# A change to a kernel

A Trainium2 kernel in raw Bass. Each change is traced through the code before it is run; then its result is given, and at the end why.

## The inputs

The reference program's inputs, by name, type and shape:

~~~text
x: float32 [10000, 512]
src: int32 [2500]
dst: int32 [2500]
edge_attr_8: float32 [2500, 8]
edge_weight: float32 [2500]
node_vec: float32 [10000]
L0_gnn_ln_g: float32 [512]
L0_gnn_ln_b: float32 [512]
L0_gnn_Wq: float32 [512, 512]
L0_gnn_bq: float32 [512]
L0_gnn_Wk: float32 [512, 512]
L0_gnn_bk: float32 [512]
L0_gnn_Wv: float32 [512, 512]
L0_gnn_bv: float32 [512]
L0_gnn_W1: float32 [512, 512]
L0_gnn_b1: float32 [512]
L0_gnn_W2: float32 [512, 512]
L0_gnn_b2: float32 [512]
L1_gnn_W0_1: float32 [512, 512]
L1_gnn_W1_1: float32 [512, 512]
L1_gnn_b1: float32 [512]
L1_gnn_W0_2: float32 [512, 512]
L1_gnn_W1_2: float32 [512, 512]
L1_gnn_b2: float32 [512]
~~~

## The kernel

This version passes the check below. Parts that the changes do not touch are left out, as marked.

~~~python
from contextlib import ExitStack
import concourse.bass as bass
from concourse import mybir
ALU = mybir.AluOpType
ACT = mybir.ActivationFunctionType
AX = mybir.AxisListType
F32 = mybir.dt.float32
F32R = mybir.dt.float32r
BF16 = mybir.dt.bfloat16
I32 = mybir.dt.int32
P = 128
D = 512
# ... lines 13 to 15 left out
T = 125
# ... lines 17 to 25 left out
TDST, TDIAG, THIRD = range(3)
# ... lines 27 to 51 left out
def build(nc, x, src, dst, attr, ew, node_vec, ln_g, ln_b, wq, bq, wk, bk, wv, bv, w1, b1, w2, b2,
# ... lines 53 to 57 left out
    SLOTS = ET * P
    FREE = (N - 2 * E) // P
    REST = N - E
# ... lines 61 to 73 left out
    neigh = dram("neigh", (SLOTS, 2 * D), F32)
    neigh1 = dram("neigh1", (SLOTS, D), F32)
# ... lines 76 to 81 left out
    def holder(stack):
        def sb(name, shape, dt=F32):
            return stack.enter_context(nc.sbuf_tensor(name, shape, dt))
        def ps(name, shape=(P, D)):
            return stack.enter_context(nc.psum_tensor(name, list(shape), F32))
        return sb, ps
    part_sems = []
    def sem(name):
        part_sems.append(nc.alloc_semaphore(name))
        return part_sems[-1]
# ... lines 92 to 95 left out
    def sems(name, n=2):
        return [sem(f"{name}_buf{i}") for i in range(n)]
# ... lines 98 to 105 left out
    def transpose_tile(bank, rows, ident, m=T):
        for k in range(KC):
            last = nc.tensor.transpose(bank[:, P * k:P * k + m], rows[0:m, P * k:P * (k + 1)], ident[0:m, 0:m])
# ... lines 109 to 118 left out
    with whole:
# ... lines 120 to 125 left out
        def edge_w(name):
            return [edge_weights.enter_context(nc.sbuf_tensor(f"{name}_{p}", [P, KC, D], F32R, side="right")) for p in ("hi", "lo")]
# ... lines 128 to 134 left out
        neigh_b = sb("neigh_b", [P, 2 * D])
        node_of = sb("node_of", [P, MID], I32)
        ones, before = sb("ones", [P, P]), sb("before", [P, P])
        with ExitStack() as ph:
# ... lines 139 to 148 left out
            p_far, p_blank = sem("p_far"), sem("p_blank")
# ... lines 150 to 158 left out
            p_place = sem("p_place")
            p_stats, p_aggr, p_dev, p_rec, p_xh = sem("p_stats"), sem("p_aggr"), sem("p_dev"), sem("p_rec"), sem("p_xh")
            p_t, p_hi, p_lo = sem("p_t"), sem("p_hi"), sem("p_lo")
            p_mm = [sem(f"p_mm_{n}") for n in "qkv"]
            p_q, p_k, p_v, p_qk, p_sc, p_row = sem("p_q"), sem("p_k"), sem("p_v"), sem("p_qk"), sem("p_sc"), sem("p_row")
            p_rank = [sem("p_rank_src"), sem("p_rank_dst")]
            CE = 5
            node_i, place_i = sb("node_i", [P, NC], I32), sb("place_i", [P, NC], I32)
            c_made, c_pos, c_list = sem("c_made"), sem("c_pos"), sem("c_list")
# ... lines 168 to 170 left out
            def project_gpsimd(pool, ahead):
                bound = {"N": pool.to_reg(N - 1), "E": pool.to_reg(E - 1)}
                def fetch(a):
                    b4, n = a.buf(4), a.use(4)
                    if not a.early(4):
                        pool.wait_ge(p_xh, a.t - 3)
                        pool.wait_ge(got_x[0][b4], 16 * n)
                        pool.wait_ge(got_x[1][b4], 16 * n)
                    for j in range(2):
                        alone(pool)
                        pool.indirect_dma_start(xg[j][b4][:, :], None, x,
                                                bass.IndirectOffsetOnAxis(ap=edge_i[:, j, a.t:a.t + 1], axis=0),
                                                bounds_check=bound["N"], oob_is_err=False).then_inc(got_x[j][b4], 16)
# ... lines 184 to 189 left out
                def send_row(a):
                    b, b4 = a.buf(), a.buf(4)
                    pool.wait_ge(p_row, a.t + 1)
                    alone(pool)
                    pool.indirect_dma_start(by_src, bass.IndirectOffsetOnAxis(ap=rank_i[:, a.t:a.t + 1], axis=0), row[b][:, :], None,
                                            bounds_check=bound["E"], oob_is_err=False).then_inc(sent_row[b4], 16)
# ... lines 196 to 203 left out
                def send_places(first, end):
                    for t in range(first, end):
                        alone(pool)
                        pool.indirect_dma_start(order, bass.IndirectOffsetOnAxis(ap=place_i[:, t:t + 1], axis=0), node_i[:, t:t + 1], None,
# ... lines 208 to 214 left out
                for b4 in range(4):
                    pool.wait_ge(sent_row[b4], 16 * (ET // 4))
                pool.wait_ge(c_list, 16 * NC)
            def project_scalar(act, ahead):
                def high(a):
# ... lines 220 to 223 left out
                    nc.scalar.activation(hi[0][b][:, :, 0:T], chunks(tp[0][:, :]), ACT.Copy)
                    nc.scalar.activation(hi[1][b][:, :, 0:T], chunks(tp[1][:, :]), ACT.Copy).then_inc(p_hi, 1)
# ... lines 226 to 231 left out
                def rank(a, j):
                    if not a.early(1):
                        act.wait_ge(p_rank[j], a.t)
                    nc.scalar.activation(waste[:, j, :], key_row[:, j, :], ACT.Sign, scale=-1.0,
                                         bias=key_col[:, j, bass.ds(a.t, 1)],
                                         accum_out=sums[:, j, bass.ds(a.t, 1)]).then_inc(p_rank[j], 1)
# ... lines 238 to 255 left out
            def project_vector(dve, ahead):
                def stats(a):
                    b, b4, n = a.buf(), a.buf(4), a.use(4)
                    for j in range(2):
                        dve.wait_ge(got_x[j][b4], 16 * n + 16)
                        nc.vector.bn_stats(st[b][:, j, :], xg[j][b4][0:T, :]).then_inc(p_stats, 1)
# ... lines 262 to 272 left out
                def norm(a):
                    b, b4 = a.buf(), a.buf(4)
# ... lines 275 to 277 left out
                    for j in range(2):
                        last = nc.vector.tensor_scalar(xh[j][b][:, :], xg[j][b4][0:T, :], mv[b][:, j, 0:1], rs[b][:, j, 1:2],
# ... lines 280 to 288 left out
                def place(a):
                    dve.wait_ge(p_rank[0], a.t + 1)
                    nc.vector.tensor_scalar(rank_i[0:T, a.t:a.t + 1], sums[:, 0, bass.ds(a.t, 1)], float(E - 1), 0.5, ALU.add, ALU.mult)\
# ... lines 292 to 302 left out
                def v_rows(a):
# ... lines 304 to 310 left out
                    nc.vector.tensor_scalar(row[b][0:T, RANKB:RANKB + 1], sums[:, 1, bass.ds(a.t, 1)], float(E - 1), 0.5, ALU.add, ALU.mult)
                    nc.vector.tensor_copy(row[b][0:T, SRC:EW + 1], edge_f[:, :, bass.ds(a.t, 1)].rearrange("p j o -> p (j o)"))
                def scores(a):
                    b = a.buf()
                    dve.wait_ge(p_qk, a.t + 1)
                    nc.vector.tensor_reduce(score[b][:, :], qk[b][:, :].rearrange("p (h d) -> p h d", h=H), axis=AX.X, op=ALU.add)\
                        .then_inc(p_sc, 1)
                def weigh(a):
                    b = a.buf()
                    dve.wait_ge(p_sc, a.t + 1)
                    nc.vector.scalar_tensor_tensor(row[b][0:T, WS:WS + H], score[b][:, :], SCALE,
                                                   attr_s[:, bass.ds(a.t, 1), :].rearrange("p o h -> p (o h)"),
# ... lines 323 to 377 left out
            with ExitStack() as ph0:
# ... lines 379 to 386 left out
                vec_in, vec_done = sem("vec_in"), sem("vec_done")
# ... lines 388 to 397 left out
                c_lane, c_end, c_one, c_count = (sem(f"c_{n}") for n in ("lane", "end", "one", "count"))
                c_f, c_run, c_tot, c_shift, c_off = (sem(f"c_{n}") for n in ("f", "run", "tot", "shift", "off"))
# ... lines 400 to 403 left out
                small_in, rows_in, edge_in, norm_in = sem("small_in"), sem("rows_in"), sem("edge_in"), sem("norm_in")
                bias_in = sem("bias_in")
                made, ident0, ident1, eps_made = sem("made"), sem("ident0"), sem("ident1"), sem("eps_made")
                w_high, w_done, bias_mm, bias_done = sem("w_high"), sem("w_done"), sem("bias_mm"), sem("bias_done")
                keys_done, far_out = sem("keys_done"), sem("far_out")
# ... lines 409 to 428 left out
                def _(act):
                    act.dma_start(gain[:, :], columns(ln_g)).then_inc(norm_in, 16)
                    act.dma_start(shift[:, :], columns(ln_b)).then_inc(norm_in, 16)
                    for rows in PARTS:
                        act.dma_start(node_row[rows, :], row_for_all(src)[rows, :]).then_inc(rows_in, 16)
# ... lines 434 to 436 left out
                    for i, w in enumerate((q_w, k_w, v_w)):
                        act.wait_ge(w_in[i], 16)
                        for k in range(KC):
                            last = nc.scalar.activation(w[0][:, k, :], stage[i][:, k, :], ACT.Copy, scale=gain[:, k:k + 1])
                        last.then_inc(w_high, 1)
                        if i == 1:
                            act.wait_ge(keys_done, 1)
                            for rows in PARTS:
                                act.dma_start(node_row[rows, :], row_for_all(dst)[rows, :]).then_inc(rows_in, 16)
# ... lines 446 to 593 left out
            with ExitStack() as ph1:
# ... lines 595 to 600 left out
                early_in = sem("early_in")
                block = ph1.enter_context(nc.Block())
                @block.sync
                def _(sp):
                    for rows, w in ((raw[0], w2), (raw[1], w01), (raw[2], w1)):
                        sp.dma_start(rows[:, :, :], weight_rows(w)).then_inc(early_in, 16)
                    sp.dma_start(half_c[:, :], row_for_all(b2, P)).then_inc(early_in, 16)
                    sp.dma_start(neigh_b[:, 0:D], row_for_all(gb1, P)).then_inc(early_in, 16)
                    sp.dma_start(neigh_b[:, D:2 * D], row_for_all(gb2, P)).then_inc(early_in, 16)
# ... lines 610 to 637 left out
        def fetch_fillers(pool, g, bound):
            for t in range(GROUP * g, GROUP * g + GROUP):
                alone(pool)
                pool.indirect_dma_start(filler[:, t:t + 1], None, order, bass.IndirectOffsetOnAxis(ap=rank_i2[:, t:t + 1], axis=0),
                                        bounds_check=bound, oob_is_err=False).then_inc(s_fill[g], 16)
        with ExitStack() as ph:
# ... lines 644 to 646 left out
            QT = 4
            NB = ET // QT
# ... lines 649 to 655 left out
            s_own, s_turn, s_next, s_rank, s_pick = (sem(f"s_{n}") for n in ("own", "turn", "next", "rank", "pick"))
# ... lines 657 to 667 left out
            banks = ps("wide", (P, NB, D))
# ... lines 669 to 674 left out
            s_in, s_w_in = sem("s_in"), sem("s_w_in")
            s_pos, s_f9, s_t = sem("s_pos"), sem("s_f9"), sem("s_t")
            s_ev, s_same, s_gap, s_run, s_top, s_d, s_e, s_sum = (sem(f"s_{n}") for n in ("ev", "same", "gap", "run", "top", "d", "e", "sum"))
            s_ev2 = sem("s_ev2")
            s_back, s_got, s_end, s_c = sem("s_back"), sem("s_got"), sem("s_end"), sem("s_c")
            s_hi, s_lo, s_w1t, s_w1h, s_w1l, s_w12, s_w12h, s_w12l, s_cmm, s_cev = (
                sem(f"s_{n}") for n in ("hi", "lo", "w1t", "w1h", "w1l", "w12", "w12h", "w12l", "cmm", "cev"))
# ... lines 682 to 684 left out
            def _(sp):
                for rows in PARTS:
                    sp.dma_start(near[rows, :, :], by_src[:, WS:ROW].rearrange("(t p) f -> p t f", p=T)[rows, :, :]).then_inc(s_in, 16)
# ... lines 688 to 714 left out
            def _(act):
                def high(i):
                    if i == 2:
                        act.wait_ge(s_w_in, 16)
                    for k in range(KC):
                        last = nc.scalar.activation(loads[i][1][0][:, k, :], stage[i][:, k, :], ACT.Copy)
                    last.then_inc(s_hi, 1)
                def high_w1(m):
                    act.wait_ge(s_w1t, m + 1)
                    nc.scalar.activation(w1t[m][0][:, :, :], turned[m].rearrange("p (k c) -> p k c", k=KC), ACT.Copy).then_inc(s_w1h, 1)
                def high_w12(m):
                    act.wait_ge(s_w12, m + 1)
                    nc.scalar.activation(attn_w[0][:, m, :], product12[m], ACT.Copy).then_inc(s_w12h, 1)
# ... lines 728 to 733 left out
                nc.scalar.activation(key9.rearrange("r (b c) -> r b c", b=NB)[:, 3:NB, :], wide_keys[:, 3:NB, :], ACT.Copy).then_inc(s_ev, 1)
                act.wait_ge(s_t, 2)
                nc.scalar.activation(val9[:, :].rearrange("r (b c) -> r b c", b=NB), wide, ACT.Copy).then_inc(s_ev2, 1)
# ... lines 737 to 742 left out
            def _(dve):
# ... lines 744 to 769 left out
                nc.vector.tensor_scalar(neigh_b[:, D:2 * D], neigh_b[:, D:2 * D], 1.0 / 3.0, None, ALU.mult)
# ... lines 771 to 782 left out
                nc.vector.tensor_copy(key9.rearrange("r (b c) -> r b c", b=NB)[:, 0:3, :], wide_keys[:, 0:3, :]).then_inc(s_ev, 1)
# ... lines 784 to 869 left out
        in_place = whole.enter_context(nc.sbuf_tensor("in_place", [P, ET], I32))
# ... lines 871 to 873 left out
        with ExitStack() as ph:
# ... lines 875 to 893 left out
            a_den, a_den_kept, a_den_read, a_den_rec, a_end = (sem(f"a_{n}") for n in ("den", "den_kept", "den_read", "den_rec", "end"))
# ... lines 895 to 898 left out
            a_blank = sem("a_blank")
            a_f, a_brow, a_dslot, a_look, a_src = sems("a_f", 5), sem("a_brow"), sem("a_dslot"), sem("a_look"), sem("a_src")
            a_w, a_w_hi, a_w_lo, a_wh, a_wl, a_tot_lo = sem("a_w"), sem("a_w_hi"), sem("a_w_lo"), sem("a_wh"), sem("a_wl"), sem("a_tot_lo")
            a_field, a_last, a_prep, a_order = sem("a_field"), sem("a_last"), sem("a_prep"), sem("a_order")
            (a_m, a_wv, a_sum, a_tot, a_val, a_tv, a_hv, a_lv, a_attn, a_u, a_y, a_st, a_ag, a_dev, a_rec, a_off,
             a_x1, a_tx, a_hx, a_lx, a_mmm, a_mcp, a_zmm, a_zcp, a_zero) = (
                sem(f"a_{n}") for n in ("m", "wv", "sum", "tot", "val", "tv", "hv", "lv", "attn", "u", "y", "st", "ag",
# ... lines 906 to 909 left out
            def _(sp):
                def load_v(a):
# ... lines 912 to 914 left out
                    for rows in PARTS:
                        sp.dma_start(vrow[b][rows, :], by_src[bass.ds(a.t * T, T), 0:D][rows, :]).then_inc(a_v[b], 16)
                def store_x1(a):
                    b = a.buf()
                    sp.wait_ge(a_x1, a.t + 1)
                    sp.dma_start(x1_src[bass.ds(a.t * P, P), :], x1[b][:, :]).then_inc(a_x1_out[b], 16)
                def store_z(a):
                    b = a.buf()
                    sp.wait_ge(a_zcp, a.t + 1)
                    sp.dma_start(z_rows[bass.ds(a.t * P, P), :], z[b][:, :]).then_inc(a_z_out[b], 16)
# ... lines 925 to 928 left out
                def load_order():
                    rows = order[0:REST, :]
                    sp.dma_start(node_of[:, 0:MID - 1], rows[0:P * (MID - 1), :].rearrange("(c p) o -> p (c o)", p=P)).then_inc(a_order, 16)
                    sp.dma_start(node_of[0:REST - P * (MID - 1), MID - 1:MID], rows[P * (MID - 1):REST, :]).then_inc(a_order, 16)
# ... lines 933 to 956 left out
            def _(pool):
                bound = {"table": pool.to_reg(4 * N - 1), "E": pool.to_reg(E - 1), "N": pool.to_reg(N - 1)}
                def clear_lists():
                    nc.gpsimd.iota(node_src[:, :], [[0, ET]], base=FAR, channel_multiplier=0).then_inc(a_src, 1)
                    nc.gpsimd.iota(in_place[:, :], [[0, ET]], base=FAR, channel_multiplier=0).then_inc(a_src, 1)
                    nc.gpsimd.iota(node4[:, :], [[0, ET]], base=8 * FAR, channel_multiplier=0).then_inc(a_src, 1)
                def find_nodes(g):
# ... lines 964 to 975 left out
                    nc.gpsimd.tensor_scalar(node4[0:T, these], src_f[:, these], 4.0, float(TDST), ALU.mult, ALU.add).then_inc(a_src, 1)
                    pool.wait_ge(a_src, done + 6)
                def fetch_x(a):
# ... lines 979 to 983 left out
                    pool.indirect_dma_start(xrow[b][:, :], None, x, bass.IndirectOffsetOnAxis(ap=node_src[:, a.t:a.t + 1], axis=0),
                                            bounds_check=bound["N"], oob_is_err=False).then_inc(a_x[b], 16)
                def fetch_fields(t):
                    pool.wait_ge(a_f[t % 5], 16 * (t // 5))
                    alone(pool)
                    pool.indirect_dma_start(fields_src[:, t, :], None, table_rows, bass.IndirectOffsetOnAxis(ap=node_src[:, t:t + 1], axis=0),
                                            bounds_check=bound["N"], oob_is_err=False).then_inc(a_f[t % 5], 16)
                def send_field(t):
                    alone(pool)
                    pool.indirect_dma_start(by_dst, bass.IndirectOffsetOnAxis(ap=rank_dst[:, t:t + 1], axis=0), by_dst_s[:, t, :], None,
# ... lines 994 to 1002 left out
                def prepare_dst():
# ... lines 1004 to 1013 left out
                    nc.gpsimd.tensor_scalar(dplace[:, 0, :], dnext[:, :], 4.0, float(TDST), ALU.mult, ALU.add).then_inc(a_prep, 1)
# ... lines 1015 to 1017 left out
                def send_slot(t):
                    alone(pool)
                    pool.indirect_dma_start(table, bass.IndirectOffsetOnAxis(ap=dplace[:, 0, t:t + 1], axis=0), dplace[:, 1, t:t + 1], None,
                                            bounds_check=bound["table"], oob_is_err=False).then_inc(a_dslot, 16)
                def look(t):
                    alone(pool)
                    pool.indirect_dma_start(in_place[:, t:t + 1], None, table, bass.IndirectOffsetOnAxis(ap=node4[:, t:t + 1], axis=0),
                                            bounds_check=bound["table"], oob_is_err=False).then_inc(a_look, 16)
                def later_weights(i, rows, w, k):
                    if i:
                        pool.wait_ge(a_w_lo, i)
                    pool.dma_start(later_w[:, :, :], weight_rows(rows)[:, k:k + 2, :]).then_inc(a_w, 16)
# ... lines 1030 to 1074 left out
            def _(act):
                def keep_total(a):
                    b = a.buf()
                    act.wait_ge(a_sum, a.t + 1)
                    nc.scalar.activation(total_hi[b][:, :], sum_ps[b][0:T, :], ACT.Copy).then_inc(a_tot, 1)
                def keep_den(a):
                    b = a.buf()
                    act.wait_ge(a_den, a.t + 1)
                    nc.scalar.activation(den_kept[b][:, :], den_ps[0:T, 0:H], ACT.Copy).then_inc(a_den_kept, 1)
                def high_wv(a):
                    b = a.buf()
                    act.wait_ge(a_wv, a.t + 1)
                    nc.scalar.activation(wv_hi[b][:, :], wvs[b][:, :], ACT.Copy).then_inc(a_wh, 1)
                def high_v(a):
# ... lines 1089 to 1092 left out
                    nc.scalar.activation(hi_v[b][:, :, 0:T], chunks(tp_v[:, :]), ACT.Copy).then_inc(a_hv, 1)
# ... lines 1094 to 1108 left out
                def high_x(a):
# ... lines 1110 to 1113 left out
                    nc.scalar.activation(hi_x[b][:, :, 0:T], chunks(tp_x[:, :]), ACT.Copy).then_inc(a_hx, 1)
                def keep_z(a):
# ... lines 1116 to 1119 left out
                    nc.scalar.activation(z[b][0:T, :], z_ps[0:T, :], ACT.Copy).then_inc(a_zcp, 1)
# ... lines 1121 to 1131 left out
            def _(dve):
                for rows in x1 + z:
                    nc.vector.memset(rows[96:P, :], 0.0).then_inc(a_blank, 1)
# ... lines 1135 to 1137 left out
                def prepare(a):
# ... lines 1139 to 1142 left out
                    nc.vector.tensor_scalar(match[b][:, 0, :], keys,
                                            near[:, bass.ds(a.t, 1), SRC - WS:SRC - WS + 1].rearrange("p o f -> p (o f)"), None, ALU.is_equal)
                    nc.vector.tensor_scalar(match[b][:, 1, :], keys, prev_key[:, bass.ds(a.t, 1)], None, ALU.is_equal).then_inc(a_m, 1)
                    dve.wait_ge(a_v[b], MOVED * n + MOVED)
                    nc.vector.tensor_tensor(wvs[b][:, :].rearrange("p (h d) -> p h d", h=H), vrow[b][:, :].rearrange("p (h d) -> p h d", h=H),
                                            e_col[:, bass.ds(a.t, 1), :].rearrange("p o h -> p h o").to_broadcast([T, H, HD]),
# ... lines 1149 to 1204 left out
                def keep_m(a):
# ... lines 1206 to 1209 left out
                    nc.vector.scalar_tensor_tensor(m_all[0:T, a.t, :], m_ps[0:T, :], fields_src[0:T, a.t, TDIAG:TDIAG + 1].bitcast(F32),
                                                   neigh_b[0:T, 0:D], ALU.mult, ALU.add).then_inc(a_mcp, 1)
# ... lines 1212 to 1293 left out
        (n_y, n_st1, n_ag1, n_dev1, n_rec1, n_off1, n_x1, n_t1, n_hi1, n_lo1, n_mm1, n_h1, n_t2, n_hi2, n_lo2, n_mm2,
         n_h2, n_s, n_st2, n_ag2, n_dev2, n_rec2, n_off2, n_res) = (
            sem(f"n_{n}") for n in ("y", "st1", "ag1", "dev1", "rec1", "off1", "x1", "t1", "hi1", "lo1", "mm1", "h1", "t2", "hi2",
# ... lines 1297 to 1313 left out
        def column(c, f):
            return fields[0:rows_of(c), c, f:f + 1]
        class NodePool:
# ... lines 1317 to 1319 left out
            def fetch_fields(self, c):
# ... lines 1321 to 1323 left out
                self.pool.indirect_dma_start(fields[0:m, c, :], None, table_rows, bass.IndirectOffsetOnAxis(ap=node_of[0:m, c:c + 1], axis=0),
                                             bounds_check=self.nodes, oob_is_err=False).then_inc(n_field[c % 4], 16)
            def fetch_mid_fields(self, c):
# ... lines 1327 to 1330 left out
                self.pool.indirect_dma_start(fields[0:m, c, :], None, table_rows, bass.IndirectOffsetOnAxis(ap=node_of[0:m, c:c + 1], axis=0),
                                             bounds_check=self.nodes, oob_is_err=False).then_inc(n_mid_field[b], 16)
            def fetch_x(self, c):
# ... lines 1334 to 1337 left out
                self.pool.indirect_dma_start(xs[b][0:m, :], None, x, bass.IndirectOffsetOnAxis(ap=node_of[0:m, c:c + 1], axis=0),
# ... lines 1339 to 1343 left out
            def send(self, c):
# ... lines 1345 to 1347 left out
                self.pool.indirect_dma_start(out, bass.IndirectOffsetOnAxis(ap=node_of[0:m, c:c + 1], axis=0), s2[c % NS][0:m, :], None,
# ... lines 1349 to 1367 left out
        def nodes_scalar(act, k):
# ... lines 1369 to 1384 left out
            def high1(c):
# ... lines 1386 to 1389 left out
                nc.scalar.activation(hi1[b][:, :, 0:m], chunks(tp1[:, :], m), ACT.Copy).then_inc(n_hi1, 1)
# ... lines 1391 to 1413 left out
        def nodes_vector(dve, k):
# ... lines 1415 to 1439 left out
            def hidden(c):
# ... lines 1441 to 1450 left out
                nc.vector.scalar_tensor_tensor(h1[b][0:m, :], bank1(c)[0:m, :], column(c, TDIAG).bitcast(F32), neigh_b[0:m, 0:D],
# ... lines 1452 to 1457 left out
            def hidden2(c):
                m, row = rows_of(c), mm2[c % 2]
                dve.wait_ge(n_mm2, c + 1)
                nc.vector.scalar_tensor_tensor(row[0:m, :], row[0:m, :], column(c, THIRD).bitcast(F32), neigh_b[0:m, D:2 * D],
# ... lines 1462 to 1468 left out
            def stats2(c):
                m, b = rows_of(c), c % 2
                dve.wait_ge(n_s, c + 1)
                nc.vector.bn_stats(st[1][b][0:m, :], s2[c % NS][0:m, :]).then_inc(n_st2, 1)
            def moments2(c):
                m, b = rows_of(c), c % 2
                dve.wait_ge(n_st2, c + 1)
                alone(dve)
                nc.vector.bn_aggr(mv[1][b][0:m, :], st[1][b][0:m, :]).then_inc(n_ag2, 1)
            def scale2(c):
                m, b = rows_of(c), c % 2
                dve.wait_ge(n_dev2, c + 1)
                if c >= 2:
                    dve.wait_ge(n_res, c - 1)
                nc.vector.reciprocal(rs[1][b][0:m, 1:2], rs[1][b][0:m, 0:1]).then_inc(n_rec2, 1)
            def offset2(c):
                m, b = rows_of(c), c % 2
                dve.wait_ge(n_rec2, c + 1)
                nc.vector.tensor_scalar(rs[1][b][0:m, 2:3], mv[1][b][0:m, 0:1], rs[1][b][0:m, 1:2], -1.0, ALU.mult, ALU.mult)\
                    .then_inc(n_off2, 1)
            node(hidden2, k - 3, FREE)
            node(stats1, k + 3)
            node(sum2, k - 3, FREE)
            node(moments1, k + 3)
            node(stats2, k - 3, FREE)
            node(hidden, k)
            node(moments2, k - 3, FREE)
            node(scale1, k + 3)
            node(low1, k + 2)
            node(offset1, k + 3)
            node(scale2, k - 3, FREE)
            node(low2, k - 1, FREE)
            node(offset2, k - 3, FREE)
        def nodes_tensor(pe, k):
            def turn1(c):
                pe.wait_ge(n_x1, c + 1)
                if c:
                    pe.wait_ge(n_lo1, c)
                transpose_tile(tp1, x1s[c % 8], ident, rows_of(c)).then_inc(n_t1, 1)
            def dense1(c):
                b = c % 2
                pe.wait_ge(n_lo1, c + 1)
                if c == FREE + 1:
                    pe.wait_ge(n_lo2, FREE)
                elif c > FREE:
                    pe.wait_ge(n_h1, c - 1)
                elif c:
                    pe.wait_ge(n_h1, c)
                product(bank1(c), hi1[b], lo1[b], dense1_w, rows_of(c)).then_inc(n_mm1, 1)
            def turn2(c):
                pe.wait_ge(n_h1, c + 1)
                if c:
                    pe.wait_ge(n_lo2, c)
                transpose_tile(tp2, h1[c % 2], ident, rows_of(c)).then_inc(n_t2, 1)
            def dense2(c):
                b = c % 2
                pe.wait_ge(n_lo2, c + 1)
                if c >= 2:
                    pe.wait_ge(n_s, c - 1)
                product(mm2[b], hi2[b], lo2[b], dense2_w, rows_of(c)).then_inc(n_mm2, 1)
            node(dense1, k)
            node(turn1, k + 2)
            node(turn2, k - 1, FREE)
            node(dense2, k - 2, FREE)
        with ExitStack() as ph:
            sb, ps = holder(ph)
            NG, NSUM, NRES, UN = 6, 2, 4, 4
            PACK, NB, NO = 8, 6, 6
            LAST = ET + MID - FREE
            g_pairs = [sb(f"g_pair{b}", [P, 2 * D]) for b in range(NG // 2)]
            g = [g_pairs[b // 2][:, D * (b % 2):D * (b % 2) + D] for b in range(NG)]
            hnb = g[2:6]
            packs = [sb(f"dst_match{i}", [P, 2 * D]) for i in range(-(-ET // PACK))]
            match = [packs[t // PACK][0:TC, TC * (t % PACK):TC * (t % PACK) + TC] for t in range(ET)]
            res = [sb(f"res{b}", [P, D]) for b in range(NRES)]
            z = res[2:4]
            hi = [sb(f"h_hi{b}", [P, KC, P], F32R) for b in range(2)]
            lo = [sb(f"h_lo{b}", [P, KC, P], F32R) for b in range(2)]
            nb = packs + g_pairs
            sum_ps = [ps(f"dst_sum{b}") for b in range(NSUM)]
# ... lines 1549 to 1554 stand in the diff
            tp = [sum_ps[0], sum_ps[1], tp2, tp1]
            mm = [mm2[0], mm2[1], out_ps, mm1]
            X0 = (MID - 8) % NX
            x1r = [xs[(X0 + b) % NX] for b in range(8)]
            r_x1, r_m, r_nb, r_out = sems("r_x1", 8), sems("r_m", NB), sems("r_nb", NB), sems("r_out", NO)
            (r_fill, r_t, r_hi, r_lo, r_mm, r_h2, r_s, r_st, r_ag, r_dev, r_rec, r_off, r_res) = (
                sem(f"r_{n}") for n in ("fill", "t", "hi", "lo", "mm", "h2", "s", "st", "ag", "dev", "rec", "off", "res"))
            h_fill, h_t, h_hi, h_lo, h_mm, h_z = (sem(f"h_{n}") for n in ("fill", "t", "hi", "lo", "mm", "z"))
            class Sums:
                def __init__(self, first):
                    nm = "c1" if first else "c2"
                    self.first = first
                    self.c0 = 0 if first else D
                    self.stores = 32 if first else 16
                    self.g, self.out = sems(f"{nm}_g", NG), sems(f"{nm}_out", NRES)
                    self.sum, self.carry, self.res = sem(f"{nm}_sum"), sem(f"{nm}_carry"), sem(f"{nm}_res")
                    self.steps = STEPS["sum1" if first else "sum2"]
                def wait_stored(self, eng):
                    for b in range(NRES):
                        eng.wait_ge(self.out[b], self.stores * (ET // NRES))
            def of_src(r):
                return r < ET
            def mid(r):
                return FREE + r - ET
            def height(r):
                return T if of_src(r) else rows_of(mid(r))
            def listed(r):
                return P if of_src(r) else rows_of(mid(r))
# ... lines 1583 to 1589 stand in the diff
                if 0 <= r < LAST:
                    part(r)
            sum1, sum2 = Sums(True), Sums(False)
            block = ph.enter_context(nc.Block())
            @block.sync
            def _(sp):
                def sums(s):
                    for t in range(ET):
                        b = t % NRES
                        sp.wait_ge(s.res, t + 1)
                        sp.dma_start(neigh[P * t:P * t + P, s.c0:s.c0 + D], res[b][:, :]).then_inc(s.out[b], 16)
                        if s.first:
                            sp.dma_start(neigh1[P * t:P * t + P, :], res[b][:, :]).then_inc(s.out[b], 16)
                        for k in share(*s.steps, t, ET):
                            nodes_sync(sp, k)
                def hidden():
                    for t in range(ET):
                        b = t % 2
                        sp.wait_ge(h_z, t + 1)
                        sp.dma_start(z2_rows[P * t:P * t + P, :], z[b][:, :]).then_inc(h_store[b], 16)
                        for k in share(*STEPS["hidden"], t, ET):
                            nodes_sync(sp, k)
                def rest():
                    def load(r):
                        m, b = height(r), r % 8
                        if r >= 8:
                            sp.wait_ge(r_s, r - 7)
                        else:
                            sp.wait_ge(n_x1, MID - 7 + r)
                        if of_src(r):
                            sp.dma_start(x1r[b][:, :], x1_src[P * r:P * r + P, :]).then_inc(r_x1[b], 16)
                        else:
                            first = P * (r - ET)
                            sp.dma_start(x1r[b][0:m, :], x1_mid[first:first + m, :]).then_inc(r_x1[b], 16)
                            sp.wait_ge(r_h2, r - NB + 1)
                            sp.dma_start(nb[r % NB][0:m, 0:D], m_mid[first:first + m, :]).then_inc(r_m[r % NB], 16)
                    for r in range(LAST):
                        if r == ET:
                            for c in range(FREE, FREE + 8):
                                sp.wait_ge(n_x1_out[c % 8], 16 * uses(MID - 1, 8, c))
                            for c in range(FREE, FREE + 2):
                                sp.wait_ge(n_m_out[c % 2], 16 * uses(MID - 1, 2, c))
                        load(r)
                    for b in range(NO):
                        sp.wait_ge(r_out[b], 16 * uses(LAST - 1, NO, b))
                    for b in range(NS):
                        sp.wait_ge(n_out[b], 16 * uses(FREE - 1, NS, b))
                sums(sum1)
                for k in range(*STEPS["bridge1"]):
                    nodes_sync(sp, k)
                hidden()
                for k in range(*STEPS["bridge2"]):
                    nodes_sync(sp, k)
                sums(sum2)
                for k in range(*STEPS["bridge3"]):
                    nodes_sync(sp, k)
                rest()
            @block.gpsimd
            def _(pool):
                bound = {"E": pool.to_reg(SLOTS - 1)}
                nodes = NodePool(pool)
                def sums(s):
                    def fetch(t):
                        b = t % NG
                        if t >= NG:
                            pool.wait_ge(s.sum, t - NG + 1)
                            pool.wait_ge(s.g[b], 16 * (t // NG))
                        alone(pool)
                        pool.indirect_dma_start(g[b][0:TC, :], None, z_rows if s.first else z2_rows,
                                                bass.IndirectOffsetOnAxis(ap=dplace[:, 2, t:t + 1], axis=0),
                                                bounds_check=bound["E"], oob_is_err=False).then_inc(s.g[b], 16)
                    for t in range(NG - 1):
                        fetch(t)
                    for t in range(ET):
                        if t + NG - 1 < ET:
                            fetch(t + NG - 1)
                        for k in share(*s.steps, t, ET):
                            nodes.step(k)
                def hidden():
                    def fetch(t):
                        b4 = t % 4
                        if t >= 4:
# ... lines 1672 to 1678 stand in the diff
                    for t in range(ET):
                        if t + 3 < ET:
                            fetch(t + 3)
                        nodes.fetch_mid_fields(FREE + t)
                        for k in share(*STEPS["hidden"], t, ET):
                            nodes.step(k)
                def rest():
                    def fetch_nb(r):
                        b = r % NB
                        pool.wait_ge(r_fill, r + 1)
# ... lines 1689 to 1695 stand in the diff
                        pool.wait_ge(r_res, r + 1)
                        alone(pool)
                        pool.indirect_dma_start(out, bass.IndirectOffsetOnAxis(ap=nodes_at(r), axis=0), rows_out[b][0:listed(r), :], None,
                                                bounds_check=nodes.nodes, oob_is_err=False).then_inc(r_out[b], 16)
                    for k in range(-4, LAST + 4):
                        last(fetch_nb, k + 3)
                        last(send, k - 3)
                sums(sum1)
                for k in range(*STEPS["bridge1"]):
                    nodes.step(k)
                sum1.wait_stored(pool)
                hidden()
                for k in range(*STEPS["bridge2"]):
                    nodes.step(k)
                pool.wait_ge(h_t, ET)
                for b in range(2):
                    pool.wait_ge(h_store[b], 16 * (ET // 2))
                sums(sum2)
                for k in range(*STEPS["bridge3"]):
                    nodes.step(k)
                for b in range(4):
                    pool.wait_ge(n_mid_field[b], 16 * ((MID - FREE) // 4))
                sum2.wait_stored(pool)
                rest()
            @block.scalar
            def _(act):
                def sums(s):
                    def carry(t):
                        b = t % NG
                        act.wait_ge(s.g[b], 16 * (t // NG) + 16)
                        if t == 0:
                            nc.scalar.activation(g[0][0:1, :], neigh_b[0:1, 0:D], ACT.Copy, scale=0.0).then_inc(s.carry, 1)
                        else:
                            act.wait_ge(s.sum, t)
                            nc.scalar.activation(g[b][0:1, :], sum_ps[(t - 1) % NSUM][0:1, :], ACT.Copy).then_inc(s.carry, 1)
                    carry(0)
                    for t in range(ET):
                        if t + 1 < ET:
                            carry(t + 1)
                        for k in share(*s.steps, t, ET):
                            nodes_scalar(act, k)
                def fill(t):
                    if t >= 4:
# ... lines 1739 to 1744 stand in the diff
                        b = t % 2
                        act.wait_ge(h_t, t + 1)
                        if t >= 2:
                            act.wait_ge(h_mm, t - 1)
                        nc.scalar.activation(hi[b][:, :, 0:T], chunks(sum_ps[b][:, :]), ACT.Relu).then_inc(h_hi, 1)
                    def keep(t):
                        b = t % 2
                        act.wait_ge(h_mm, t + 1)
                        if t >= 2:
                            act.wait_ge(h_store[b], 16 * (t // 2))
                        else:
                            act.wait_ge(sum1.out[2 + b], sum1.stores * (ET // NRES))
                        nc.scalar.activation(z[b][0:T, :], out_ps[0:T, :], ACT.Copy).then_inc(h_z, 1)
                    for t in range(ET):
                        if t + 3 < ET:
                            fill(t + 3)
                        high(t)
                        if t >= 1:
                            keep(t - 1)
                        for k in share(*STEPS["hidden"], t, ET):
                            nodes_scalar(act, k)
                    keep(ET - 1)
                def fill_nb(r):
                    if r >= NB:
                        act.wait_ge(r_h2, r - NB + 1)
# ... lines 1770 to 1778 stand in the diff
                def rest():
                    def high(r):
                        m, b = height(r), r % 2
                        act.wait_ge(r_t, r + 1)
                        if r >= 2:
                            act.wait_ge(r_mm, r - 1)
                        else:
                            act.wait_ge(n_mm2, FREE)
                        nc.scalar.activation(hi2[b][:, :, 0:m], chunks(tp[r % 4][:, :], m), ACT.Relu).then_inc(r_hi, 1)
                    def deviation(r):
                        m, b = height(r), r % 2
                        act.wait_ge(r_ag, r + 1)
                        if r >= 2:
                            act.wait_ge(r_res, r - 1)
                        nc.scalar.activation(rs[1][b][0:m, 0:1], mv[1][b][0:m, 1:2], ACT.Sqrt, bias=eps[0:m, 2:3]).then_inc(r_dev, 1)
                    def finish(r):
                        m, b = height(r), r % 2
                        act.wait_ge(r_off, r + 1)
                        row = rows_out[r % NO][0:m, :]
                        nc.scalar.activation(row, row, ACT.Identity, scale=rs[1][b][0:m, 1:2], bias=rs[1][b][0:m, 2:3]).then_inc(r_res, 1)
                    for k in range(0, LAST + 4):
                        last(high, k)
                        last(fill_nb, k + 4)
                        last(finish, k - 3)
                        last(deviation, k - 2)
                sums(sum1)
                for t in range(3):
                    fill(t)
                for k in range(*STEPS["bridge1"]):
                    nodes_scalar(act, k)
                hidden()
                for k in range(*STEPS["bridge2"]):
                    nodes_scalar(act, k)
                sums(sum2)
                rest_first()
                for k in range(*STEPS["bridge3"]):
                    nodes_scalar(act, k)
                rest()
            @block.vector
            def _(dve):
                def prepare(t):
                    dve.wait_ge(s_key, t + 1)
                    nc.vector.tensor_scalar(match[t], keys_rows, dcol[:, t, 0:1], dcol[:, t, 1:2], ALU.is_equal, ALU.mult).then_inc(s_m, 1)
                def sums(s):
                    def keep_sum(t):
                        b = t % NRES
                        dve.wait_ge(s.sum, t + 1)
                        if t + 1 < ET:
                            dve.wait_ge(s.carry, t + 2)
                        if t >= NRES:
                            dve.wait_ge(s.out[b], s.stores * (t // NRES))
                        nc.vector.tensor_scalar(res[b][0:TC, :], sum_ps[t % NSUM][0:TC, :], 1.0 if s.first else 1.0 / 3.0, None, ALU.mult)\
                            .then_inc(s.res, 1)
                    for t in range(ET):
                        if s.first and t + 3 < ET:
                            prepare(t + 3)
                        keep_sum(t)
                        for k in share(*s.steps, t, ET):
                            nodes_vector(dve, k)
                def hidden():
                    def low(t):
                        b = t % 2
                        dve.wait_ge(h_hi, t + 1)
                        nc.vector.scalar_tensor_tensor(lo[b][:, :, 0:T], chunks(sum_ps[b][:, :]), 0.0, hi[b][:, :, 0:T].bitcast(F32),
                                                       ALU.max, ALU.subtract).then_inc(h_lo, 1)
                    for t in range(ET):
                        low(t)
                        for k in share(*STEPS["hidden"], t, ET):
                            nodes_vector(dve, k)
                def rest():
                    def low(r):
                        m, b = height(r), r % 2
                        dve.wait_ge(r_hi, r + 1)
                        nc.vector.scalar_tensor_tensor(lo2[b][:, :, 0:m], chunks(tp[r % 4][:, :], m), 0.0, hi2[b][:, :, 0:m].bitcast(F32),
                                                       ALU.max, ALU.subtract).then_inc(r_lo, 1)
                    def hidden(r):
                        m, row = height(r), mm[r % 4]
                        dve.wait_ge(r_mm, r + 1)
                        dve.wait_ge(r_nb[r % NB], 16 * uses(r, NB))
                        nc.vector.scalar_tensor_tensor(row[0:m, :], row[0:m, :], third(r), nb[r % NB][0:m, D:2 * D], ALU.mult, ALU.add)\
                            .then_inc(r_h2, 1)
                    def total(r):
                        m, b = height(r), r % NO
                        dve.wait_ge(r_h2, r + 1)
                        dve.wait_ge(r_x1[r % 8], (16 * uses(r, 8) if of_src(r) else
# ... lines 1864 to 1867 left out
                    def stats(r):
                        m, b = height(r), r % 2
                        dve.wait_ge(r_s, r + 1)
                        nc.vector.bn_stats(st[1][b][0:m, :], rows_out[r % NO][0:m, :]).then_inc(r_st, 1)
                    def moments(r):
                        m, b = height(r), r % 2
# ... lines 1874 to 1876 left out
                    def scale(r):
                        m, b = height(r), r % 2
                        dve.wait_ge(r_dev, r + 1)
                        nc.vector.reciprocal(rs[1][b][0:m, 1:2], rs[1][b][0:m, 0:1]).then_inc(r_rec, 1)
                    def offset(r):
                        m, b = height(r), r % 2
# ... lines 1883 to 1896 left out
                for rows in res:
                    nc.vector.memset(rows[96:P, :], 0.0).then_inc(s_blank, 1)
# ... lines 1899 to 1914 left out
            def _(pe):
# ... lines 1916 to 1934 left out
                def hidden():
                    def turn(t):
# ... lines 1937 to 1940 left out
                        transpose_tile(sum_ps[b], hnb[t % 4], ident).then_inc(h_t, 1)
# ... lines 1942 to 1954 left out
                def rest():
                    def turn(r):
                        pe.wait_ge(r_nb[r % NB], 16 * uses(r, NB))
# ... lines 1958 to 1963 left out
                        transpose_tile(tp[r % 4], nb[r % NB][:, 0:D], ident, height(r)).then_inc(r_t, 1)
                    def dense(r):
# ... lines 1966 to 1971 left out
                        product(mm[r % 4], hi2[b], lo2[b], dense2_w, height(r)).then_inc(r_mm, 1)
# ... lines 1973 to 2013 left out
~~~

## The check

Each version is built for the chip and then run in the instruction-level simulator with its race detector on. The run must end, and the outputs must be finite and agree with the reference within bounds. A version can fail by a data race, a semaphore race, a deadlock, NaN or inf, wrong values, a read of memory that it has not written, or a refusal by the build. The simulator fills memory that was never written with NaN and refuses most reads of bytes that still belong to an earlier tile.

## Change 1, to the kernel above

~~~diff
--- before.py
+++ after.py
@@ -1549,6 +1549,7 @@
             keys_ps = ps("dst_keys")
             out_ps = keys_ps
             keys_rows = keys_ps[0:TC, 0:TC]
+            h_blank, r_blank = sem('h_blank'), sem('r_blank')
             s_blank, s_key, s_m = sem("s_blank"), sem("s_key"), sem("s_m")
             h_nb, h_store = sems("h_nb", 4), sems("h_store")
             rows_out = s2 + res[0:NO - NS]
@@ -1583,7 +1584,7 @@
             def nodes_at(r):
                 return node_src[:, r:r + 1] if of_src(r) else node_of[0:height(r), mid(r):mid(r) + 1]
             def slots_at(r):
-                return in_place[0:T, r:r + 1] if of_src(r) else column(mid(r), TDST)
+                return in_place[:, r:r + 1] if of_src(r) else column(mid(r), TDST)
             def third(r):
                 return (fields_src[0:T, r, THIRD:THIRD + 1] if of_src(r) else column(mid(r), THIRD)).bitcast(F32)
             def last(part, r):
@@ -1672,7 +1673,7 @@
                             pool.wait_ge(h_nb[b4], 16 * (t // 4))
                         pool.wait_ge(h_fill, t + 1)
                         alone(pool)
-                        pool.indirect_dma_start(hnb[b4][0:T, :], None, neigh1, bass.IndirectOffsetOnAxis(ap=in_place[0:T, t:t + 1], axis=0),
+                        pool.indirect_dma_start(hnb[b4][:, :], None, neigh1, bass.IndirectOffsetOnAxis(ap=in_place[:, t:t + 1], axis=0),
                                                 bounds_check=bound["E"], oob_is_err=False, compute_op=ALU.add).then_inc(h_nb[b4], 16)
                     for t in range(3):
                         fetch(t)
@@ -1689,7 +1690,7 @@
                         if not of_src(r):
                             pool.wait_ge(r_m[b], 16 * uses(r, NB, ET + (r - ET) % NB))
                         alone(pool)
-                        pool.indirect_dma_start(nb[b][0:height(r), :], None, neigh, bass.IndirectOffsetOnAxis(ap=slots_at(r), axis=0),
+                        pool.indirect_dma_start(nb[b][0:listed(r), :], None, neigh, bass.IndirectOffsetOnAxis(ap=slots_at(r), axis=0),
                                                 bounds_check=bound["E"], oob_is_err=False, compute_op=ALU.add).then_inc(r_nb[b], 16)
                     def send(r):
                         b = r % NO
@@ -1739,6 +1740,8 @@
                         act.wait_ge(h_t, t - 3)
                     else:
                         act.wait_ge(sum1.sum, ET - NG + t + 1)
+                        nc.scalar.activation(hnb[t % 4][96:P, :], neigh_b[96:P, 0:D], ACT.Copy).then_inc(h_blank, 1)
+                        act.wait_ge(h_blank, t + 1)
                     nc.scalar.activation(hnb[t % 4][0:T, :], m_all[0:T, t, :], ACT.Copy).then_inc(h_fill, 1)
                 def hidden():
                     def high(t):
@@ -1770,9 +1773,12 @@
                     else:
                         act.wait_ge(sum2.sum, ET)
                     m, rows = height(r), nb[r % NB]
+                    if r < NB:
+                        nc.scalar.activation(rows[96:P, 0:D], neigh_b[96:P, 0:D], ACT.Copy).then_inc(r_blank, 1)
+                        act.wait_ge(r_blank, r + 1)
                     if of_src(r):
                         nc.scalar.activation(rows[0:m, 0:D], m_all[0:T, r, :], ACT.Copy)
-                    nc.scalar.activation(rows[0:m, D:2 * D], neigh_b[0:m, D:2 * D], ACT.Copy).then_inc(r_fill, 1)
+                    nc.scalar.activation(rows[0:listed(r), D:2 * D], neigh_b[0:listed(r), D:2 * D], ACT.Copy).then_inc(r_fill, 1)
                 def rest_first():
                     for r in range(4):
                         fill_nb(r)
~~~

### Trace

1. The hunks in order.
   - Two semaphores, `h_blank` and `r_blank`, are allocated.
   - `slots_at` for source tiles yields `in_place[:, r:r + 1]` (128 rows instead of 125).
   - Hidden `fetch` accumulates into `hnb[b4][:, :]` with 128 offsets, from `neigh1`.
   - `fetch_nb` accumulates into `nb[b][0:listed(r), :]`, from `neigh`.
   - `fill(t)` for t < 4 first copies `neigh_b[96:P, 0:D]` into `hnb[t % 4][96:P, :]`, increments `h_blank`, and waits for it.
   - `fill_nb(r)` for r < NB does the same into `rows[96:P, 0:D]` with `r_blank`. The D:2D copy grows to `listed(r)` rows.

2. Sizes. `banks = ps("wide", (P, NB, D))` with NB = ET // 4 is limited to 8 banks, so ET is at most 32. `fill` waits for `sum1.sum` at ET - 6 + t + 1 before touching g[2 + t], which needs ET mod 6 = 2; 32 and 8 fit, and 32 is taken. SLOTS = 4096 then. TC is not printed, but `memset(rows[96:P, :], 0.0)` on `res`, whose sums write `[0:TC]`, suggests TC is below 128. Rows TC..127 of the g buffers and packs may therefore be unwritten before this phase.

3. Shapes. For a source tile `listed(r)` is P = 128, destination `nb[b][0:128, :]` is 1024 wide like `neigh`, and the offsets are `in_place[:, r:r+1]`, 128 of them. For a mid tile, `listed` and `height` are both `rows_of(mid(r))`, matching `column(mid(r), TDST)`. In hidden, `hnb` is 512 wide like `neigh1`, with 128 rows and 128 offsets. `listed` is defined beside `height`, and `send` already uses it. The shapes agree.

4. Are offsets in partitions 125..127 written? `nc.gpsimd.iota(in_place[:, :], [[0, ET]], base=FAR, channel_multiplier=0)` covers all 128 partitions. `look` gathers into `in_place[:, t:t + 1]` using `node4[:, t:t + 1]`; only `node4[0:T, these]` is overwritten, so the last three rows keep 8*FAR, beyond the `4 * N - 1` bound, and `in_place` keeps FAR there.

5. Is FAR also beyond the new bound, SLOTS - 1 = 4095? `node_src` is filled with FAR and used under bound N - 1, where FAR must be dropped. FREE = (N - 2E) // P requires N of at least 2E = 8000. FAR is thus above 4095, and `oob_is_err=False` drops those rows. Were it in range, three junk rows would change, and nobody uses them: `transpose_tile` reads `rows[0:m]`, and DVE's `hidden` reads `[0:m]`. Finite values would survive either way.

6. Does an accumulating DMA touch unwritten destination bytes? An accumulate reads its destination, by the Trainium skill's DMA page. For hidden, buffers t = 0..3 are g[2]..g[5]. The blank writes rows 96..127, then the m_all copy writes 0..124, so all 128 rows are written. At t = 4 the buffer recurs and only 0..124 are refilled; 125..127 still hold the blank. At t = 31 (buffer 3) the same holds.

7. For the rest, r = 0..5 blanks rows 96..127 of columns 0:D in nb[0..5] (packs 0..3, g_pairs 0 and 1). The D:2D copy writes 0..127, and m_all writes 0..124 of 0:D. So the full 128 x 1024 destination is written. At r = 6 the blank is skipped, but the buffer is nb[0], already blanked; D:2D is rewritten over 128 rows. For r = ET = 32 the buffer is nb[2]; `m_mid` is loaded into `[0:m, 0:D]`, with D:2D filled to the same height. No hole remains.

8. Is the blank's source written? `sp.dma_start(neigh_b[:, 0:D], row_for_all(gb1, P))` targets every partition, and `tensor_scalar(neigh_b[:, D:2 * D], ...)` already reads and writes all 128 rows of the other half. The loads belong to an earlier block; copies in later phases already read `neigh_b`.

9. Is the blank ordered against the fill that overlaps it on rows 96..124? Queue order is not completion. `act.wait_ge(h_blank, t + 1)` stands between, as does `act.wait_ge(r_blank, r + 1)`. Only ACT increments each semaphore, once per trip: t = 0 gives 1, t = 3 gives 4; r = 0 gives 1, r = 5 gives 6. Each wait follows its own increment, so none can starve or be met by another increment. The increment rides on the activation, so it marks completion.

10. Blank against earlier readers of g: for t = 0 it comes after `act.wait_ge(sum1.sum, ET - NG + t + 1)` = 27, so matmul 26, which read g[2], is done, along with its gather and carry. For t = 3 the value is 30, matmul 29, g[5]. The added copies sit after that wait. In `fill_nb`, r < 6 goes through `act.wait_ge(sum2.sum, ET)`, so every matmul reading packs and g pairs has finished.

11. Blank against the DMA: the accumulate waits for `h_fill` at t + 1, and `h_fill` is incremented by the copy issued after ACT observed `h_blank`. The rest uses `r_fill` likewise; its m_all copy carries no increment, but the blank was waited for before either copy. That m_all copy is unchanged; the two copies touch separate columns. The Trainium skill calls ScalarE's queue strict FIFO, so the increment on the later copy follows the earlier one.

12. Does the wider D:2D copy at r = 6 collide with the accumulate of r = 0 on rows 125..127? It waits for `r_h2` at 1; DVE's `hidden(0)` first waits `r_nb[0]` at its full count. That DMA has landed on all 128 rows. The `m_mid` load waits on `r_h2` too. In sum2, the gathers into g wait for `h_t` = ET; the wait lines in `turn` are left out, though its transpose needs the accumulated rows.

13. Legality: ACT operands start at partition 96 with 32 rows, or at 0 with up to 128, in SBUF, fp32. No buffer is added. Two semaphores are added against the 256 on the core, of which some are reserved; the total is not printable, since the release in `holder` or nearby is left out. The printed names alive in this phase amount to under that.

14. Forecast: the version should pass. The riskiest access is the accumulate into rows 125..127; it is closed by the `[96:P]` blank copies, their own waits, and FAR lying beyond the bound. What remains open is the unseen semaphore total and the unprinted `turn` waits.

Verdict before the run: it passes the check (chance of passing: 88 in 100).

### Result

The version passed the check. It also gave the right result on a Trainium2 chip.

## Why change 1 passed

A near version failed with a data race:

~~~text
RaceCondition: Single-core race (core 0)
WRITE(g_pair1) without proper synchronization with prior op WRITE(g_pair1) which is Activation instruction #409, but this WRITE is only synchronized with Activation instructions through #406.
Prior Instruction I-7931 : ACT Activation wait:S[c1_sum]>=15 out=[dt.float32@g_pair1_set+98304:[[1024, 32], [1, 512]]] in=[dt.float32@neigh_b_set+98304:[[1024, 32], [1, 512]], 0, 1, 0] func=ActivationFunctionType.Copy 
Current Instruction I-7932 : ACT Activation out=[dt.float32@g_pair1_set:[[1024, 125], [1, 512]]] in=[dt.float32@m_all_set:[[10240, 125], [1, 512]], 0, 1, 0] func=ActivationFunctionType.Copy  update:S[h_fill]++1
~~~

From that version to this one:

~~~diff
--- before.py
+++ after.py
@@ -1550,4 +1550,5 @@
             out_ps = keys_ps
             keys_rows = keys_ps[0:TC, 0:TC]
+            h_blank, r_blank = sem('h_blank'), sem('r_blank')
             s_blank, s_key, s_m = sem("s_blank"), sem("s_key"), sem("s_m")
             h_nb, h_store = sems("h_nb", 4), sems("h_store")
@@ -1740,5 +1741,6 @@
                     else:
                         act.wait_ge(sum1.sum, ET - NG + t + 1)
-                        nc.scalar.activation(hnb[t % 4][96:P, :], neigh_b[96:P, 0:D], ACT.Copy)
+                        nc.scalar.activation(hnb[t % 4][96:P, :], neigh_b[96:P, 0:D], ACT.Copy).then_inc(h_blank, 1)
+                        act.wait_ge(h_blank, t + 1)
                     nc.scalar.activation(hnb[t % 4][0:T, :], m_all[0:T, t, :], ACT.Copy).then_inc(h_fill, 1)
                 def hidden():
@@ -1773,5 +1775,6 @@
                     m, rows = height(r), nb[r % NB]
                     if r < NB:
-                        nc.scalar.activation(rows[96:P, 0:D], neigh_b[96:P, 0:D], ACT.Copy)
+                        nc.scalar.activation(rows[96:P, 0:D], neigh_b[96:P, 0:D], ACT.Copy).then_inc(r_blank, 1)
+                        act.wait_ge(r_blank, r + 1)
                     if of_src(r):
                         nc.scalar.activation(rows[0:m, 0:D], m_all[0:T, r, :], ACT.Copy)
~~~

The riskiest spot is the new pair of ScalarE writes. `nc.scalar.activation(hnb[t % 4][96:P, :], ...)` writes rows 96 to 127, and the fill right behind it writes rows 0 to 124 of the same buffer. They share rows 96 to 124, 29 rows. `act.wait_ge(h_blank, t + 1)` holds the fill until the blank has incremented `h_blank`; `r_blank` does the same in `fill_nb`.

The near version lacks the increments and waits. Its message names the pair: I-7931, writing 32 rows at g_pair1+98304 (row 96, since 96 × 1024 = 98304), against I-7932, writing 125 rows from g_pair1 with `h_fill`. That is t = 0, buffer `g[2]`. The message shows this pair unordered: two overlapping writes on ScalarE need a wait or an explicit drain between them. The `r_blank` pair has the same shape; the message does not name it, so its race there is likely, not run.

The blank also gives the 128-row accumulates (`compute_op=ALU.add`) a written destination. Rows 125 to 127 are never refilled in columns 0:D of source tiles, and in_place's last three rows keep the iota value FAR, which the bound drops.

The trace in hindsight. The forecast was right; step 9 decided it.

Step 2's "32 and 8 fit" leaves out 20, its "32 is taken" is false and its "SLOTS = 4096" is 2560: the message's `c1_sum>=15` at t = 0 gives ET = 20, and `m_all`'s stride 10240 = 20 × 512 agrees. So step 5's "4095" is 2559, and its "2E = 8000" is likely 5000 (20 × 125 edges). Step 6's last trip "t = 31" is t = 19. Step 7's "packs 0..3, g_pairs 0 and 1" is packs 0..2 and g_pairs 0..2; its "r = ET = 32" is r = 20, still nb[2]. Step 10's 27, 26, 30 and 29 are 15, 14, 18 and 17. The conclusions survive.

Steps 12 and 13 rested on left-out lines; the pass settles the semaphore total for the build and the `turn` waits for the simulator.

To carry over. When a blanking write is added ahead of a fill on ScalarE and the two overlap in both rows and columns, check that a wait that covers the blanking write's completion, or an explicit drain, stands before the fill, because the checker does not take issue order there as completion.
